# A change to a kernel

A Trainium2 kernel in raw Bass. Each change is traced through the code before it is run; then its result is given, and at the end why.

## The inputs

From the reference program:

~~~python
kernel_name = 'mk_flamingo_gated_d1_seqx_r8_338a50'
~~~

The reference program's inputs, by name, type and shape:

~~~text
x: float32 [128, 64, 128]
ctx_1024: float32 [128, 64, 128]
mask_1x1xSxS2_ff0: float32 [1, 1, 64, 64]
mask_BxS2_ik0: int32 [128, 64]
g_xattn: float32 [1]
g_ffn: float32 [1]
L0_xattn_Wq: float32 [128, 128]
L0_xattn_bq: float32 [128]
L0_xattn_Wk: float32 [128, 128]
L0_xattn_bk: float32 [128]
L0_xattn_Wv: float32 [128, 128]
L0_xattn_bv: float32 [128]
L0_xattn_Wo: float32 [128, 128]
L0_xattn_bo: float32 [128]
L0_ffn_router_w: float32 [128, 8]
L0_ffn_router_b: float32 [8]
L0_ffn_w1: float32 [8, 128, 512]
L0_ffn_b1: float32 [8, 512]
L0_ffn_gate: float32 [8, 512]
L0_ffn_w2: float32 [8, 512, 128]
L0_ffn_b2: float32 [8, 128]
L0_ffn_sw1: float32 [128, 256]
L0_ffn_sb1: float32 [256]
L0_ffn_sgate: float32 [256]
L0_ffn_sw2: float32 [256, 128]
L0_ffn_sb2: float32 [128]
L0_ffn_shared_weight: float32 []
L0_ffn_ln_g: float32 [128]
L0_ffn_ln_b: float32 [128]
~~~

## The kernel

This version passes the check below. Parts that the changes do not touch are left out, as marked.

~~~python
from contextlib import ExitStack
import numpy as np
import concourse.bass as bass
from concourse import mybir
from concourse.alu_op_type import AluOpType as ALU
ACT = mybir.ActivationFunctionType
F32 = mybir.dt.float32
BF16 = mybir.dt.bfloat16
I32 = mybir.dt.int32
F32R = mybir.dt.float32r
X = mybir.AxisListType.X
P = 128
D = 128
H = 16
DK = D // H
# ... lines 16 to 18 left out
E = 8
F = 512
FS = 256
QT = 4
QW = QT * D
VS = 48
ROW = D + 2
SL = 256
# ... lines 27 to 34 left out
C_JM = C_TRI + P
# ... lines 36 to 40 left out
def split(ve, done, high, low, x):
    sem, then = done
    ve.tensor_copy(high, x).then_inc(sem, 1)
    then()
    ve.tensor_tensor(low, x, high.bitcast(F32), ALU.subtract).then_inc(sem, 1)
def product(pe, out, a, b):
    (ah, al), (bh, bl) = a, b
    pe.matmul(out, ah, bh, start=True, stop=False)
    pe.matmul(out, ah, bl, start=False, stop=False)
    return pe.matmul(out, al, bh, start=False, stop=True)
# ... lines 51 to 65 left out
def bass_kernel(nc, a, out):
    NT = a["x"].shape[0] // 2
    TOK = NT * P
# ... lines 69 to 77 left out
def wait_alone(eng, s, value, passed):
    eng.wait_ge(s, value)
    eng.sem_inc(passed, 1)
def tools(nc, ctx):
    def sb(name, shape, dt=F32):
        return ctx.enter_context(nc.sbuf_tensor(name, shape, dt))
    def sem(name):
        return ctx.enter_context(nc.semaphore(name))
# ... lines 86 to 88 left out
def shared_memory(nc, ctx, NT):
    sb, sem = tools(nc, ctx)
    m = Shared()
    m.x_all = sb("x_all", [P, NT * D])
    m.xn2T = sb("xn2T", [P, NT * D])
    m.weight = sb("weight", [P, NT, 2])
    m.cst = sb("cst", [P, C_TOKEN + NT + steps_listed(NT)])
    m.gates = sb("gates", [P, 4])
    m.count = sb("count", [P, E])
# ... lines 98 to 100 left out
    m.sw1 = sb("sw1", [P, FS])
    m.sw2 = sb("sw2", [P, FS // P, D])
    m.scols = sb("scols", [P, 3, FS // P])
    m.sb2_row = sb("sb2_row", [P, D])
    m.ln_row = sb("ln_row", [P, 2, D])
    m.shared_in = sem("shared_in")
    m.banks = [ctx.enter_context(nc.psum_tensor(f"bank{i}", [P, 512], F32)) for i in range(8)]
# ... lines 108 to 113 left out
def attention(nc, a, NT, lists, m):
    NQ = NT // QT
    x_all, xn2T, weight, cst, gates, count = m.x_all, m.xn2T, m.weight, m.cst, m.gates, m.count
    xn2, slots, scattered, banks = m.xn2, m.slots, m.scattered, m.banks
# ... lines 118 to 120 left out
    with ExitStack() as ctx:
        sb, sem = tools(nc, ctx)
# ... lines 123 to 139 left out
        keep = sb("keep", [P, QW])
# ... lines 141 to 200 left out
        def need(eng, s, item, per=1, k=None, total=NT, apart=False):
# ... lines 202 to 207 left out
            if apart and not isinstance(item, int):
                wait_alone(eng, s, item * per + k, passed)
            else:
                eng.wait_ge(s, item * per + k)
# ... lines 212 to 225 left out
        block = ctx.enter_context(nc.Block())
        @block.sync
        def _(sp):
            sp.dma_start(cst[:, :], a["consts"]).then_inc(const_in, 16)
            for t, n in ((w_att, "w_att"), (srcm, "src_mask"), (router, "router"), (cols[:, 0:3], "b_att")):
                sp.dma_start(t if n == "b_att" else t[:], a[n]).then_inc(const_in, 16)
            sp.dma_start(bo_tmp[:, :], a["bo"].unsqueeze(0).broadcast_to([P, D])).then_inc(const_in, 16)
            sp.dma_start(gates[:, 0:3], a["gates"].unsqueeze(0).broadcast_to([P, 3])).then_inc(const_in, 16)
            def load(q, par):
                need(sp, cT_done, q - 2, total=NQ)
                need(sp, mask_ready, q - 2, total=NQ)
                need(sp, keep_ready, q - 2, total=NQ)
                rows = bass.ds(q * QW, QW)
                done = quad_in[par]
                sp.dma_start(x_all[:, cols_of(q * QT, QT)].rearrange("p (t d) -> p t d", t=QT),
                             x_rows[rows, :].rearrange("(t p) d -> p t d", p=P)).then_inc(done, 16)
                sp.dma_start(ctx_in[:, par, :].rearrange("p (t d) -> p t d", t=QT),
                             c_rows[rows, :].rearrange("(t p) d -> p t d", p=P)).then_inc(done, 16)
                pads = pad_mask[bass.ds(q * 2 * QT, 2 * QT), :]
                for b in range(2):
                    src = pads.rearrange("(t b) k -> b t k", b=2)[b:b + 1].broadcast_to([S, QT, S])
                    sp.dma_start(pad_q[b * S:(b + 1) * S, par], src).then_inc(done, 16)
                sp.dma_start(pad_k[:, par].rearrange("p (b k) -> p b k", k=S),
                             pads.unsqueeze(0).broadcast_to([P, 2 * QT, S])).then_inc(done, 16)
            load(0, 0)
            load(1, 1)
            if NQ // 2 > 1:
                with sp.Fori(1, NQ // 2) as j:
                    load(j * 2, 0)
                    load(j * 2 + 1, 1)
            sp.dma_start(m.sw1[:, :], a["sw1"]).then_inc(m.shared_in, 16)
            for i, n in enumerate(("sgate", "sb1")):
                sp.dma_start(m.scols[:, i, :], a[n]).then_inc(m.shared_in, 16)
            sp.dma_start(m.sw2[:, :, :], a["sw2"].rearrange("(c f) d -> f c d", f=P)).then_inc(m.shared_in, 16)
            sp.dma_start(m.sb2_row[:, :], a["sb2"].unsqueeze(0).broadcast_to([P, D])).then_inc(m.shared_in, 16)
            for i, n in enumerate(("ln_g", "ln_b")):
                sp.dma_start(m.ln_row[:, i, :], a[n].unsqueeze(0).broadcast_to([P, D])).then_inc(m.shared_in, 16)
        LOADS = 5
        CONSTS = 16 * 7
        def quad_loaded(eng, j, par, dq, apart=False):
# ... lines 266 to 269 left out
        def _(pe):
# ... lines 271 to 390 left out
        def _(ve):
            ve.wait_ge(const_in, CONSTS)
            ve.tensor_copy(tri_bf[:, :], cst[:, C_TRI:C_TRI + P]).then_inc(setup_dve, 1)
            ve.tensor_copy(count[:, :], cst[:, C_BASE:C_BASE + E]).then_inc(setup_dve, 1)
            ve.tensor_scalar(cols[:, 3:4], cols[:, 0:1], float(DK) ** -0.5, None, ALU.mult).then_inc(setup_dve, 1)
            ve.tensor_copy(bv_mat[:, :], cols[:, 2:3].broadcast_to([P, P])).then_inc(setup_dve, 1)
            ve.wait_ge(setup_pe, 1)
            ve.wait_ge(setup_act, 1)
            ve.tensor_tensor(bo_tmp[:, :], att_ps[:, 0:D], bo_tmp[:, :], ALU.add).then_inc(setup_dve, 1)
            ve.wait_ge(setup_dve, 5)
            ve.tensor_scalar(bo_row[:, :], bo_tmp[:, :], gates[:, 0:1], None, ALU.mult).then_inc(setup_dve, 1)
# ... lines 402 to 406 left out
            ve.tensor_scalar(gates[:, 2:3], gates[:, 2:3], 1.0, None, ALU.add).then_inc(setup_dve, 1)
            ve.wait_ge(setup_dve, 10)
            ve.reciprocal(gates[:, 2:3], gates[:, 2:3]).then_inc(setup_dve, 1)
# ... lines 410 to 425 left out
            def add_mask(n, u, par, q, h):
# ... lines 427 to 430 left out
                ve.tensor_tensor(prob[:, u, h * 512:(h + 1) * 512].rearrange("p (h k) -> p h k", k=S),
                                 sc_ps[h][:, :].rearrange("p (h k) -> p h k", k=S),
                                 mask[:, par, u, :].unsqueeze(1).broadcast_to([P, H // 2, S]),
                                 ALU.add).then_inc(masked, 1)
# ... lines 435 to 438 left out
            def add_out(n, u, q):
                need(ve, wo_done, n)
                need(ve, xb_ready, q, total=NQ)
                xs = x_all[:, cols_of(n)]
                ve.scalar_tensor_tensor(out=xs, in0=out_ps[:, 0:D], scalar=gates[:, 0:1], in1=xs,
                                        op0=ALU.mult, op1=ALU.add).then_inc(x2_ready, 1)
            def out_stats(n, u):
                need(ve, x2_ready, n, apart=True)
                ve.bn_stats(st2[:, u, :], x_all[:, cols_of(n)]).then_inc(stats2, 1)
            def in_stats(j, par, q, dq):
                quad_loaded(ve, j, par, dq, apart=True)
                for t in range(QT):
                    ve.bn_stats(st1[:, t, :], x_all[:, cols_of((q + dq) * QT + t)]).then_inc(stats1, 1)
# ... lines 452 to 519 left out
            def route_b(i, q, par):
# ... lines 521 to 528 left out
                elif i == 1:
                    ve.tensor_scalar(s2, p2, 1.0, None, ALU.add).then_inc(rb_step, 1)
                elif i == 2:
                    need(ve, pref_copied, q, per=2, k=1, total=NQ)
                    ve.tensor_tensor(count[:, :], out_ps[:, P + QT * E:P + (QT + 1) * E], count[:, :],
                                     ALU.add).then_inc(pref_copied, 1)
# ... lines 535 to 540 left out
                elif i == 5:
# ... lines 542 to 546 left out
                    ve.tensor_reduce(slotf[:, :, 1], rt[:, 1], X, ALU.add).then_inc(rb_step, 1)
# ... lines 548 to 554 left out
            def keys(q):
# ... lines 556 to 558 left out
                ve.scalar_tensor_tensor(out=kT[:, :], in0=fb_ps[:, :], scalar=cols[:, 1:2], in1=keep[:, :],
                                        op0=ALU.add, op1=ALU.mult).then_inc(kT_ready, 1)
# ... lines 561 to 608 left out
        def _(ac):
            ac.wait_ge(const_in, CONSTS)
            ac.activation(gates[:, 0:2], gates[:, 0:2], ACT.Tanh).then_inc(setup_act, 1)
            ac.activation(gates[:, 2:3], gates[:, 2:3], ACT.Exp, scale=-1.0).then_inc(setup_act, 1)
            ac.wait_ge(setup_dve, 9)
            ac.wait_ge(setup_pool, 3)
            def step(j):
                for v in range(2 * QT):
# ... lines 617 to 619 left out
                    if u == 3 and exists(q + 2, NQ):
                        need(ac, ln_step, q + 2, per=LN_STEPS, total=NQ + 4)
                        need(ac, xT_done, q + 1, total=NQ)
                        for t in range(QT):
                            ac.activation(xn[:, t * P:(t + 1) * P], x_all[:, cols_of((q + 2) * QT + t)], ACT.Identity,
                                          bias=ln_s[:, t:t + 1], scale=ln_r[:, t:t + 1]).then_inc(xn_ready, 1)
# ... lines 626 to 647 left out
                    if u == 1 and exists(q - 2, NQ):
                        need(ac, ln_step, q + 2, per=LN_STEPS, total=NQ + 4)
                        need(ac, scattered[par], j - 2, per=16 * 2 * QT, total=NQ // 2)
                        for t in range(QT):
                            ac.activation(xn2[:, par, t, 0:D], x_all[:, cols_of((q - 2) * QT + t)], ACT.Identity,
                                          bias=ln_s[:, QT + t:QT + t + 1], scale=ln_r[:, QT + t:QT + t + 1])\
                              .then_inc(xn2_ready, 1)
                    if u == 1 and exists(q + 1, NQ):
                        need(ac, q_done, q + 1, total=NQ)
                        for g in range(NG):
                            r = slice(32 * g, 32 * g + 32)
                            ac.activation(qg[r, 1 - par, g, :], fa_ps[r, :], ACT.Identity, bias=cols[r, 3:4],
                                          scale=float(DK) ** -0.5).then_inc(q_ready, 1)
                    if u == 2 and exists(q - 2, NQ):
                        need(ac, lg_done, q - 2, total=NQ)
                        ac.activation(LT[:, :], fb_ps[:, 0:P], ACT.Identity, bias=rb).then_inc(LT_ready, 1)
                        ac.dma_start(xn2T[:, cols_of((q - 2) * QT, QT)], x2T[:, par, :]).then_inc(x2T_kept[par], 16)
                    if u == 2 and exists(q + 1, NQ):
                        need(ac, kT_ready, q + 1, total=NQ)
                        for i in range(HG):
                            dst = kbd[:, 1 - par, :, i, :]
                            ac.activation(dst, kT[:, :].rearrange("p (b k) -> p b k", k=S), ACT.Copy,
                                          scale=cst[:, C_JM + i:C_JM + i + 1]).then_inc(k_ready, 1)
# ... lines 671 to 682 left out
        def _(po):
            po.memset(qg[:, :, :, :], 0.0).then_inc(setup_pool, 1)
            po.memset(vb[:, :, :, :, :], 0.0).then_inc(setup_pool, 1)
            po.memset(ones_bf[:, :], 1.0).then_inc(setup_pool, 1)
            po.memset(head_ones[:, :], 0.0).then_inc(setup_pool, 1)
            po.wait_ge(setup_pool, 4)
            for c in range(2):
                po.memset(head_ones[c * S:(c + 1) * S, 16 + DK * c:16 + DK * c + DK], 1.0).then_inc(setup_pool, 1)
            po.wait_ge(setup_pool, 6)
            po.wait_ge(const_in, CONSTS)
            po.wait_ge(setup_dve, 9)
# ... lines 694 to 696 left out
            def step(j):
                for v in range(2 * QT):
# ... lines 699 to 701 left out
                    if exists(n, NT):
                        need(po, maxed, n)
                        ps = prob[:, u, :].rearrange("p (h k) -> p h k", k=S)
                        po.tensor_tensor(ps, ps, mx[:, u, :].unsqueeze(2).broadcast_to([P, H, S]),
                                         ALU.subtract).then_inc(subbed, 1)
                    if u == 0 and exists(q + 1, NQ):
                        p2 = quad_loaded(po, j, par, 1)
                        need(po, kT_ready, q, total=NQ, apart=True)
                        po.tensor_scalar(keep[:, :], pad_k[:, p2, :], 0, 0.0, ALU.is_equal, ALU.is_equal).then_inc(keep_ready, 1)
                        po.tensor_scalar(mask[:, p2], pad_q[:, p2], 0, NEG, ALU.is_equal, ALU.mult).then_inc(mask_tmp, 1)
                        need(po, mask_tmp, q + 1, total=NQ)
                        po.tensor_tensor(mask[:, p2], mask[:, p2], srcm[:, :].unsqueeze(1).broadcast_to([P, QT, S]),
                                         ALU.add).then_inc(mask_ready, 1)
                        need(po, xn_ready, q + 1, per=QT, total=NQ, apart=True)
                        xs = x_all[:, cols_of((q + 1) * QT, QT)].rearrange("p (t d) -> p t d", t=QT)
                        po.tensor_tensor(xs, xs, bo_row[:, :].unsqueeze(1).broadcast_to([P, QT, D]),
                                         ALU.add).then_inc(xb_ready, 1)
# ... lines 719 to 721 left out
                        scatter(q - 3, 1 - par, range(2, 5))
                    if u == 3 and exists(q - 3, NQ - 2):
                        scatter(q - 3, 1 - par, range(5, 8))
            loop(po, step, J0, J1)
def experts(nc, a, NT, REGION, lists, results, m):
# ... lines 727 to 742 stand in the diff
        b1g_c = sb("b1g_c", [P, FC, E])
        b2_row = sb("b2_row", [P, E, D])
        pad_rows = sb("pad_rows", [P, E + 1, 2, ROW])
        tf = sb("tf", [P, 4, E])
        trips = sb("trips", [P, E], I32)
# ... lines 748 to 754 left out
        meta = sb("meta", [P, 2, 2, 2])
        b2_now = sb("b2_now", [P, 2, D])
        destf = sb("destf", [P, 2, 2])
        dest = sb("dest", [P, 2, 2, 1], I32)
        rT = sb("rT", [P, 2, 2, SL])
# ... lines 760 to 787 stand in the diff
            return eng.value_load(expert_of[0:1, bass.ds(t, 1)], min_val=0, max_val=E - 1)
        block = ctx.enter_context(nc.Block())
        @block.sync
        def _(sp):
            sp.dma_start(gate_c[:, :, :], a["gate"]).then_inc(biases_in, 16)
            sp.dma_start(b1g_c[:, :, :], a["b1"]).then_inc(biases_in, 16)
            sp.dma_start(b2_row[:, :, 0:D], a["b2"].unsqueeze(0).broadcast_to([P, E, D])).then_inc(biases_in, 16)
            sp.wait_ge(table_ready, 1)
            sp.wait_ge(pads_ready, 2)
            for e in range(E):
                at = sp.value_load(ends[0:1, e:e + 1], min_val=e * REGION, max_val=e * REGION + TOK)
                sp.dma_start(lists[bass.ds(at, SL), :].rearrange("(t p) d -> p t d", p=P), pad_rows[:, e])\
                  .then_inc(pads_in, 16)
            for i in range(3):
                sp.dma_start(lists[E * REGION + i * SL:E * REGION + (i + 1) * SL, :]
                             .rearrange("(t p) d -> p t d", p=P), pad_rows[:, E]).then_inc(pads_in, 16)
            sp.wait_ge(pads_in, 16 * (E + 3))
            for i in range(2):
                sp.wait_ge(m.scattered[i], 16 * 2 * QT * (NQ // 2))
            def load(t, par, wait=True):
                at = sp.value_load(row_of[0:1, bass.ds(t, 1)], min_val=0, max_val=E * REGION + 2 * SL)
                if wait:
                    sp.wait_ge(turned, t - 1)
                    sp.wait_ge(meta_read, t - 1)
                sp.dma_start(rows[:, par], lists[bass.ds(at, SL), :].rearrange("(t p) d -> p t d", p=P))\
                  .then_inc(rows_in[par], 16)
            load(0, 0, False)
            load(1, 1, False)
            iterations(sp, lambda t, par, i: load(t + 2, par))
            n = sp.value_load(pairs[0:1, 0:1], min_val=TOK // SL, max_val=(T - 3) // 2)
            for i in range(2):
                wait_apart(sp, rows_in[i], n * 16 + 16)
                wait_apart(sp, sent[i], n * 32)
# ... lines 821 to 855 stand in the diff
                    pe.wait_ge(rT_ready, t * 2 - 2)
                for h in range(2):
                    last = pe.transpose(t_ps[par][:, h * P:(h + 1) * P], rows[:, par, h, 0:D], ident)
                last.then_inc(turned, 1)
            def first_layer(t, par):
                pe.wait_ge(rT_ready, t * 2 + 2)
                pe.wait_ge(w1_ready, t + 1)
                if not isinstance(t, int) or t >= 2:
                    pe.wait_ge(gelued, (t - 1) * FC)
                for c in range(FC):
                    last = product(pe, h_ps[par][c // 2][:, (c % 2) * SL:(c % 2 + 1) * SL],
                                   [w1_now[:, par, i, c * P:(c + 1) * P].bitcast(F32R) for i in range(2)],
                                   [rT[:, par, i, :].bitcast(F32R) for i in range(2)])
                    if c % 2:
                        last.then_inc(h_done, 1)
            def second_layer(t, par, e):
                if not isinstance(t, int) or t >= 2:
                    pe.wait_ge(y_ready, t - 1)
                for h in range(2):
                    for c in range(FC):
                        if h == 0:
                            pe.wait_ge(gelued, t * FC + c + 1)
                        last = pe.matmul(y_ps[par][:, h * D:(h + 1) * D], hT[:, par, c, h * P:(h + 1) * P],
                                      w2[:, bass.ds(e, 1), c, :].rearrange("p a d -> p (a d)"),
                                      start=(c == 0), stop=(c == FC - 1))
# ... lines 881 to 891 stand in the diff
                second_layer(t, par, expert(pe, t))
            iterations(pe, body)
        @block.scalar
        def _(ac):
            halves = [slice(k * E // 2, (k + 1) * E // 2) for k in range(2)]
            for es in halves:
# ... lines 898 to 917 stand in the diff
                if not isinstance(t, int) or t >= 2:
                    ac.wait_ge(y_done, t - 1)
                for c in range(FC):
                    if c == 2:
                        if not isinstance(t, int) or t >= 2:
                            ac.wait_ge(y_ready, t - 1)
                        ac.activation(b2_now[:, par, :], b2_row[:, bass.ds(e, 1), :].rearrange("p a d -> p (a d)"),
                                      ACT.Copy).then_inc(b2_ready, 1)
                    if c % 2 == 0:
                        ac.wait_ge(h_done, t * HB + c // 2 + 1)
                    ac.activation(hT[:, par, c, :], h_ps[par][c // 2][:, (c % 2) * SL:(c % 2 + 1) * SL], ACT.Gelu,
                                  bias=b1g_c[:, c, bass.ds(e, 1)], scale=gate_c[:, c, bass.ds(e, 1)])\
                      .then_inc(gelued, 1)
            iterations(ac, body)
# ... lines 932 to 952 stand in the diff
              .then_inc(shared_scaled, 1)
            steps = [0]
            def then(ins):
                steps[0] += 1
                ins.then_inc(plan_step, 1)
                ve.wait_ge(plan_step, steps[0])
            n, cum, gap = tf[:, 0], tf[:, 1], tf[:, 2]
            def table(part):
                if part == 0:
                    then(ve.tensor_tensor(n, count[:, :], cst[:, C_BASE:C_BASE + E], ALU.subtract))
                    then(ve.tensor_scalar(n, n, float(SL - 1), None, ALU.add))
                    then(ve.tensor_copy(trips[:, :], n))
                    then(ve.tensor_scalar(trips[:, :], trips[:, :], SL.bit_length() - 1, None,
                                          ALU.logical_shift_right))
                    then(ve.tensor_copy(cum, trips[:, :]))
                    then(ve.tensor_scalar(gap, cum, -float(SL), float(REGION), ALU.mult, ALU.add))
                elif part == 1:
                    for e in range(1, E):
                        then(ve.tensor_tensor(cum[:, e:e + 1], cum[:, e - 1:e], cum[:, e:e + 1], ALU.add))
                elif part == 2:
                    then(ve.tensor_tensor(begun[:, :, :],
                                          cst[:, C_TOKEN + NT:C_TOKEN + NT + T].unsqueeze(2).broadcast_to([P, T, E]),
                                          cum.unsqueeze(1).broadcast_to([P, T, E]), ALU.is_ge))
                    then(ve.tensor_reduce(step_f[:, 0], begun[:, :, :], X, ALU.add))
                    then(ve.tensor_scalar(expert_of[:, :], step_f[:, 0], float(E - 1), None, ALU.min))
                else:
                    then(ve.tensor_tensor(begun[:, :, :], begun[:, :, :], gap.unsqueeze(1).broadcast_to([P, T, E]),
                                          ALU.mult))
                    then(ve.tensor_reduce(step_f[:, 1], begun[:, :, :], X, ALU.add))
                    then(ve.scalar_tensor_tensor(out=row_of[:, :], in0=cst[:, C_TOKEN + NT:C_TOKEN + NT + T],
                                                 scalar=float(SL), in1=step_f[:, 1], op0=ALU.mult, op1=ALU.add))
                    then(ve.tensor_scalar(tf[:, 3, 0:1], cum[:, E - 1:E], 1.0, None, ALU.add))
# ... lines 985 to 1010 stand in the diff
                if not isinstance(t, int) or t >= 2:
                    ve.wait_ge(dest_ready, t - 1)
                ve.tensor_copy(meta[:, par], rows[:, par, :, D:ROW]).then_inc(meta_read, 1)
            def take_rows(t, par):
                ve.wait_ge(turned, t + 1)
                if not isinstance(t, int) or t >= 2:
                    ve.wait_ge(h_done, (t - 1) * HB)
                split(ve, (rT_ready, lambda: ve.wait_ge(rT_ready, t * 2 + 1)), rT[:, par, 0, :].bitcast(F32R),
                      rT[:, par, 1, :].bitcast(F32R), t_ps[par][:, 0:SL])
            def take_weights(t, par):
                e = expert(ve, t)
                if not isinstance(t, int) or t >= 2:
                    wait_apart(ve, h_done, (t - 1) * HB)
                ve.tensor_copy(w1_now[:, par, :, :].rearrange("p i f -> p (i f)").bitcast(F32R),
                               w1[:, bass.ds(e, 1), :, :].rearrange("p a i f -> p (a i f)").bitcast(F32R))\
                  .then_inc(w1_ready, 1)
            def take_dest(t, par, i):
                wait_apart(ve, meta_read, t + 1)
                ve.tensor_scalar(destf[:, par], meta[:, par, :, 0], step_f[:, 0, bass.ds(t, 1)], -float(TOK),
                                 ALU.is_equal, ALU.mult).then_inc(destf_ready, 1)
                if not isinstance(i, int) or i >= 1:
                    ve.wait_ge(sent[par], i * 32)
                wait_apart(ve, destf_ready, t + 1)
                ve.tensor_tensor(dest[:, par, :, 0], destf[:, par], meta[:, par, :, 1], ALU.add).then_inc(dest_ready, 1)
            ve.wait_ge(table_ready, 1)
# ... lines 1036 to 1042 stand in the diff
            take_weights(2, 0)
            def body(t, par, i):
                take_rows(t + 2, par)
                take_weights(t + 3, 1 - par)
                take_dest(t, par, i)
                ve.wait_ge(b2_ready, t + 1)
                ve.wait_ge(y_done, t + 1)
# ... lines 1050 to 1056 stand in the diff
                scatter_rows(po, lists, m, par, range(2 * QT))
            po.memset(pad_rows[:, :, :, :], 0.0).then_inc(pads_ready, 1)
            po.wait_ge(pads_ready, 1)
            po.memset(pad_rows[:, :, :, D:D + 1], -1.0)
            for e in range(E + 1):
                for h in range(2):
# ... lines 1063 to 1075 stand in the diff
                wait_apart(po, y_ready, t + 1)
                for h in range(2):
                    po.indirect_dma_start(results[:, :], bass.IndirectOffsetOnAxis(ap=dest[:, par, h, :], axis=0),
                                          y[:, par, h, :], None).then_inc(sent[par], 16)
            iterations(po, body)
def combine(nc, a, NT, results, out, m):
    GT = 2 * QT
    GW = GT * D
# ... lines 1084 to 1090 stand in the diff
        yin = sb("yin", [P, 2, 2, GT, D])
        second = sb("second", [P, 2, GT, D])
        acc = sb("acc", [P, 3, GT, D])
        normed = sb("normed", [P, 2, GT, D])
        st = sb("st", [P, 2, GT, 6])
        mv = sb("mv3", [P, GT, 2])
        tmp = sb("tmp", [P, 3, GT])
# ... lines 1098 to 1103 stand in the diff
        stored = [sem(f"stored{i}") for i in range(2)]
        N_STEPS = 14
        A_STEPS = GT + 1
        block = ctx.enter_context(nc.Block())
        def parts(g):
            return [(0, GT)] if g < NGR - 1 else [(0, H), (H, GT)]
        @block.sync
        def _(sp):
            def load(g):
                if g >= 2:
                    sp.wait_ge(acc_step, (g - 1) * A_STEPS)
                for k in range(2):
                    sp.dma_start(yin[:, g % 2, k], results[g * GW + k * TOK:g * GW + k * TOK + GW, :]
# ... lines 1117 to 1122 stand in the diff
                if t == 0:
# ... lines 1124 to 1132 stand in the diff
                ve.wait_ge(acc_step, g * A_STEPS + GT)
                ve.tensor_tensor(acc[:, g % 3], acc[:, g % 3], second[:, g % 2], ALU.add).then_inc(acc_step, 1)
            def stats(g, t):
                if t == 0:
                    ve.wait_ge(acc_step, g * A_STEPS + A_STEPS)
                ve.bn_stats(st[:, g % 2, t, :], acc[:, g % 3, t, :]).then_inc(stat_step, 1)
            def norm(i, g):
# ... lines 1140 to 1144 left out
                if i == 0:
                    if g >= 2:
                        ve.wait_ge(scaled, (g - 1) * GT)
                    ve.wait_ge(stat_step, g * GT + GT)
                    for t in range(GT):
                        ins = ve.bn_aggr(mv[:, t, :], st[:, par, t, :])
                elif i == 1:
                    ins = ve.tensor_scalar(v, mv[:, :, 1], EPS, None, ALU.add)
# ... lines 1153 to 1166 left out
            def finish(g):
                for i, (lo, hi) in enumerate(parts(g)):
                    ve.wait_ge(scaled, g * GT + hi)
# ... lines 1170 to 1175 left out
                    ve.tensor_tensor(res[:, g % 2, lo:hi], res[:, g % 2, lo:hi],
                                     x_all[:, (g * GT + lo) * D:(g * GT + hi) * D].rearrange("p (t d) -> p t d", d=D),
                                     ALU.add).then_inc(res_step, 1)
# ... lines 1179 to 1190 left out
            for i in range(N_STEPS):
                norm(i, NGR - 1)
            finish(NGR - 2)
            finish(NGR - 1)
        @block.scalar
        def _(ac):
            def weigh(g):
                ac.wait_ge(y_in[g % 2], (g // 2) * 32 + 32)
                if g >= 2:
                    ac.wait_ge(acc_step, (g - 1) * A_STEPS)
                for t in range(GT):
                    ac.activation(second[:, g % 2, t, :], yin[:, g % 2, 1, t, :], ACT.Copy,
                                  scale=weight[:, g * GT + t, 1:2]).then_inc(weighed, 1)
            def scale(g):
                ac.wait_ge(n_step, g * N_STEPS + N_STEPS)
                if g >= 2:
                    ac.wait_ge(res_step, (g - 1) * 2)
                for t in range(GT):
                    ac.activation(normed[:, g % 2, t, :], acc[:, g % 3, t, :], ACT.Identity, bias=rr[:, g % 2, 1, t:t + 1],
                                  scale=rr[:, g % 2, 0, t:t + 1]).then_inc(scaled, 1)
            def store(g):
                for i, (lo, hi) in enumerate(parts(g)):
# ... lines 1213 to 1221 stand in the diff
                if g + 2 < NGR:
                    weigh(g + 2)
            store(NGR - 1)
            for i in range(2):
                ac.wait_ge(stored[i], 8 * NGR + 16 * i)
def build_inputs(inputs):
# ... lines 1228 to 1235 left out
    f32["gates"] = np.concatenate([g["g_xattn"], g["g_ffn"], g["L0_ffn_shared_weight"].reshape(1)])
# ... lines 1237 to 1241 left out
    for n in ("w1", "b1", "gate", "w2", "b2", "sw1", "sb1", "sgate", "sw2", "sb2", "ln_g", "ln_b"):
# ... lines 1243 to 1260 left out
~~~

## The check

Each version is built for the chip and then run in the instruction-level simulator with its race detector on. The run must end, and the outputs must be finite and agree with the reference within bounds. A version can fail by a data race, a semaphore race, a deadlock, NaN or inf, wrong values, a read of memory that it has not written, or a refusal by the build. The simulator fills memory that was never written with NaN and refuses most reads of bytes that still belong to an earlier tile.

## Change 1, to the kernel above

~~~diff
--- before.py
+++ after.py
@@ -727,16 +727,12 @@
     TOK = NT * P
     NQ = NT // QT
     FC = F // P
-    SC = FS // P
     HB = FC * SL // 512
     T = steps_listed(NT)
-    xn2T, cst, gates, count, banks = m.xn2T, m.cst, m.gates, m.count, m.banks
-    sw1, sw2, scols, sb2_row, shared_in = m.sw1, m.sw2, m.scols, m.sb2_row, m.shared_in
+    cst, gates, count, banks = m.cst, m.gates, m.count, m.banks
+    sw2, scols, sb2_row, shared_in = m.sw2, m.scols, m.sb2_row, m.shared_in
     with ExitStack() as ctx:
         sb, sem = tools(nc, ctx)
-        hs = sb("hs", [P, 2, SC, QW])
-        sw1_hl = sb("sw1_hl", [P, 2, FS])
-        xs_hl = sb("xs_hl", [P, 2, 2, QW])
         w1 = sb("w1", [P, E, 2, F])
         w2 = sb("w2", [P, E, FC, D])
         gate_c = sb("gate_c", [P, FC, E])
@@ -760,28 +756,28 @@
         w1_now = sb("w1_now", [P, 2, 2, F])
         hT = sb("hT", [P, 2, FC, SL])
         y = sb("y", [P, 2, 2, D])
-        sh_ps, sy_ps = [banks[0:2], banks[2:4]], banks[4:6]
         h_ps, y_ps, t_ps = [banks[0:2], banks[2:4]], banks[4:6], banks[6:8]
         biases_in, w1_in, w2_in = sem("biases_in"), sem("w1_in"), sem("w2_in")
         shared_scaled, biases_ready = sem("shared_scaled"), sem("biases_ready")
-        sh_done, sh_gelued, sy_done, kept = (sem(n) for n in ("sh_done", "sh_gelued", "sy_done", "kept"))
         plan_step, pads_ready, pads_in, table_ready = (sem(n) for n in ("plan_step", "pads_ready", "pads_in", "table_ready"))
         rows_in = [sem(f"rows_in{i}") for i in range(2)]
         meta_read, turned, rT_ready = (sem(n) for n in ("meta_read", "rows_turned", "rT_ready"))
         h_done, gelued, y_done, y_ready = (sem(n) for n in ("h_done", "gelued", "y_done", "y_ready"))
         destf_ready, dest_ready, w1_ready, b2_ready = (sem(n) for n in ("destf_ready", "dest_ready", "w1_ready", "b2_ready"))
-        w_split, sw1_split, xs_split = sem("w_split"), sem("sw1_split"), sem("xs_split")
+        w_split = sem("w_split")
         sent = [sem(f"sent{i}") for i in range(2)]
-        biased = sem("biased")
         passed = sem("e_passed")
         SHARED_IN = 16 * 7
+        HEAD = 8
+        assert HEAD // 2 < TOK // SL
         def wait_apart(eng, s, value):
             wait_alone(eng, s, value, passed)
-        def iterations(eng, body):
+        def iterations(eng, body, head=1):
             n = eng.value_load(pairs[0:1, 0:1], min_val=TOK // SL, max_val=(T - 3) // 2)
-            body(0, 0, 0)
-            body(1, 1, 0)
-            with eng.Fori(1, n) as i:
+            for i in range(head):
+                body(i * 2, 0, i)
+                body(i * 2 + 1, 1, i)
+            with eng.Fori(head, n) as i:
                 body(i * 2, 0, i)
                 body(i * 2 + 1, 1, i)
         def expert(eng, t):
@@ -821,35 +817,6 @@
         @block.tensor
         def _(pe):
             ident = cst[:, C_ID:C_ID + P]
-            def hidden(q, par):
-                for c in range(SC):
-                    if not isinstance(q, int) or q >= 2:
-                        pe.wait_ge(sh_gelued, (q - 2) * SC + c + 1)
-                    if c == 0:
-                        pe.wait_ge(xs_split, q * 2 + 2)
-                    product(pe, sh_ps[par][c][:, :],
-                            [sw1_hl[:, i, c * P:(c + 1) * P].bitcast(F32R) for i in range(2)],
-                            [xs_hl[:, par, i, :].bitcast(F32R) for i in range(2)]).then_inc(sh_done, 1)
-            def second(q, par):
-                pe.wait_ge(sh_gelued, q * SC + SC)
-                if not isinstance(q, int) or q >= 2:
-                    pe.wait_ge(kept, q - 1)
-                for t in range(QT):
-                    for c in range(SC):
-                        last = pe.matmul(sy_ps[par][:, t * D:(t + 1) * D], hs[:, par, c, t * P:(t + 1) * P],
-                                      sw2[:, c, :], start=(c == 0), stop=(c == SC - 1))
-                last.then_inc(sy_done, 1)
-            pe.wait_ge(shared_in, SHARED_IN)
-            pe.wait_ge(sw1_split, 2)
-            hidden(0, 0)
-            hidden(1, 1)
-            pe.wait_ge(shared_scaled, 3)
-            second(0, 0)
-            with pe.Fori(1, NQ // 2) as j:
-                hidden(j * 2, 0)
-                second(j * 2 - 1, 1)
-                hidden(j * 2 + 1, 1)
-                second(j * 2, 0)
             def turn(t, par, i):
                 pe.wait_ge(rows_in[par], i * 16 + 16)
                 if not isinstance(t, int) or t >= 2:
@@ -881,11 +848,8 @@
                 last.then_inc(y_done, 1)
             for t in range(2):
                 turn(t, t, 0)
-            second(NQ - 1, 1)
-            pe.wait_ge(sh_gelued, NQ * SC)
             first_layer(0, 0)
             pe.wait_ge(w2_in, 32)
-            pe.wait_ge(kept, NQ)
             def body(t, par, i):
                 first_layer(t + 1, 1 - par)
                 turn(t + 2, par, i + 1)
@@ -898,20 +862,7 @@
                 ac.dma_start(w1[:, es, 1, :], a["w1"][es].rearrange("e d f -> d e f")).then_inc(w1_in, 16)
             for es in halves:
                 ac.dma_start(w2[:, es], a["w2"][es].rearrange("e (c f) d -> f e c d", f=P)).then_inc(w2_in, 16)
-            ac.wait_ge(shared_scaled, 1)
-            def shared_gelu(q, par):
-                for c in range(SC):
-                    if c == 0 and (not isinstance(q, int) or q >= 2):
-                        ac.wait_ge(sy_done, q - 1)
-                    ac.wait_ge(sh_done, q * SC + c + 1)
-                    ac.activation(hs[:, par, c, :], sh_ps[par][c][:, :], ACT.Gelu, bias=scols[:, 2, c:c + 1],
-                                  scale=scols[:, 0, c:c + 1]).then_inc(sh_gelued, 1)
-            shared_gelu(0, 0)
-            shared_gelu(1, 1)
-            with ac.Fori(1, NQ // 2) as j:
-                shared_gelu(j * 2, 0)
-                shared_gelu(j * 2 + 1, 1)
-            ac.wait_ge(biases_ready, 1)
+            ac.wait_ge(biases_ready, 2)
             ac.wait_ge(table_ready, 1)
             def body(t, par, i):
                 e = expert(ac, t)
@@ -932,21 +883,7 @@
         @block.vector
         def _(ve):
             ve.wait_ge(shared_in, SHARED_IN)
-            def split_tokens(q, par):
-                if not isinstance(q, int) or q >= 2:
-                    wait_apart(ve, sh_done, (q - 1) * SC)
-                split(ve, (xs_split, lambda: wait_apart(ve, xs_split, q * 2 + 1)), xs_hl[:, par, 0, :].bitcast(F32R),
-                      xs_hl[:, par, 1, :].bitcast(F32R), xn2T[:, bass.ds(q * QW, QW)])
-            def keep(q, par):
-                ve.wait_ge(sy_done, q + 1)
-                out = xn2T[:, bass.ds(q * QW, QW)].rearrange("p (t d) -> p t d", d=D)
-                ve.tensor_tensor(out, sy_ps[par][:, :].rearrange("p (t d) -> p t d", d=D),
-                                 sb2_row[:, :].unsqueeze(1).broadcast_to([P, QT, D]), ALU.add).then_inc(kept, 1)
-            split(ve, (sw1_split, lambda: ve.wait_ge(sw1_split, 1)), sw1_hl[:, 0, :].bitcast(F32R),
-                  sw1_hl[:, 1, :].bitcast(F32R), sw1[:, :])
-            split_tokens(0, 0)
             ve.tensor_tensor(scols[:, 2, :], scols[:, 0, :], scols[:, 1, :], ALU.mult).then_inc(shared_scaled, 1)
-            split_tokens(1, 1)
             ve.tensor_scalar(sw2[:, :, :], sw2[:, :, :], gates[:, 2:3], None, ALU.mult).then_inc(shared_scaled, 1)
             ve.tensor_scalar(sb2_row[:, :], sb2_row[:, :], gates[:, 2:3], None, ALU.mult).then_inc(shared_scaled, 1)
             ve.tensor_scalar(m.ln_row[:, :, :], m.ln_row[:, :, :], gates[:, 1:2], None, ALU.mult)\
@@ -985,26 +922,17 @@
                     then(ve.tensor_copy(pairs[:, :], tf[:, 3, 0:1]))
                     then(ve.tensor_scalar(pairs[:, :], pairs[:, :], 1, None, ALU.logical_shift_right))
                     ve.tensor_copy(ends[:, :], count[:, :]).then_inc(table_ready, 1)
-            for q in range(4):
-                table(q)
-                split_tokens(q + 2, q % 2)
-                keep(q, q % 2)
+            for part in range(4):
+                table(part)
             ve.wait_ge(biases_in, 48)
             ve.tensor_tensor(b1g_c[:, :, :], b1g_c[:, :, :], gate_c[:, :, :], ALU.mult).then_inc(biases_ready, 1)
-            first = max(4, NQ - 2 - E)
-            for q in range(4, first):
-                split_tokens(q + 2, q % 2)
-                keep(q, q % 2)
-            ve.wait_ge(w1_in, 32)
-            es = 0
-            for q in range(first, NQ - 1):
-                if q + 2 < NQ:
-                    split_tokens(q + 2, q % 2)
-                keep(q, q % 2)
-                while es < E and (q == NQ - 2 or es * (NQ - 2 - first) < E * (q + 1 - first)):
-                    split(ve, (w_split, lambda: ve.wait_ge(w_split, es * 2 + 1)), w1[:, es, 0, :].bitcast(F32R),
-                          w1[:, es, 1, :].bitcast(F32R), w1[:, es, 1, :])
-                    es += 1
+            ve.wait_ge(shared_scaled, 4)
+            ve.tensor_tensor(b2_row[:, :, :], b2_row[:, :, :], sb2_row[:, :].unsqueeze(1).broadcast_to([P, E, D]),
+                             ALU.add).then_inc(biases_ready, 1)
+            for es in range(E):
+                ve.wait_ge(w1_in, 16 + 16 * (2 * es // E))
+                split(ve, (w_split, lambda: ve.wait_ge(w_split, es * 2 + 1)), w1[:, es, 0, :].bitcast(F32R),
+                      w1[:, es, 1, :].bitcast(F32R), w1[:, es, 1, :])
             ve.wait_ge(w_split, 2 * E)
             def take_meta(t, par, i):
                 ve.wait_ge(rows_in[par], i * 16 + 16)
@@ -1036,7 +964,6 @@
             take_weights(0, 0)
             take_rows(0, 0)
             take_weights(1, 1)
-            keep(NQ - 1, 1)
             for t in range(2):
                 take_meta(t, t, 0)
             take_rows(1, 1)
@@ -1050,7 +977,13 @@
                 ve.tensor_tensor(y[:, par], y_ps[par][:, 0:2 * D].rearrange("p (h d) -> p h d", d=D),
                                  b2_now[:, par, 0:D].unsqueeze(1).broadcast_to([P, 2, D]), ALU.add).then_inc(y_ready, 1)
                 take_meta(t + 2, par, i + 1)
-            iterations(ve, body)
+                if isinstance(t, int) and t < HEAD:
+                    for q in range(t * NQ // HEAD, (t + 1) * NQ // HEAD):
+                        add_bias(q)
+            def add_bias(q):
+                xs = m.x_all[:, q * QW:(q + 1) * QW].rearrange("p (t d) -> p t d", t=QT)
+                ve.tensor_tensor(xs, xs, m.ln_row[:, 1, :].unsqueeze(1).broadcast_to([P, QT, D]), ALU.add)
+            iterations(ve, body, HEAD // 2)
         @block.gpsimd
         def _(po):
             for par in range(2):
@@ -1063,13 +996,6 @@
                     last = po.tensor_scalar(pad_rows[:, e, h, D + 1:ROW], cst[:, C_PART:C_PART + 1],
                                             float(2 * TOK + e * SL + h * P), None, ALU.add)
             last.then_inc(pads_ready, 1)
-            po.wait_ge(shared_scaled, 4)
-            def add_bias(q):
-                xs = m.x_all[:, bass.ds(q * QW, QW)].rearrange("p (t d) -> p t d", t=QT)
-                po.tensor_tensor(xs, xs, m.ln_row[:, 1, :].unsqueeze(1).broadcast_to([P, QT, D]), ALU.add)\
-                  .then_inc(biased, 1)
-            with po.Fori(0, NQ) as q:
-                add_bias(q)
             po.wait_ge(table_ready, 1)
             def body(t, par, i):
                 po.wait_ge(dest_ready, t + 1)
@@ -1084,7 +1010,9 @@
     H = GT // 2
     NGR = NT // GT
     TOK = NT * P
-    x_all, shared, weight, ln_row = m.x_all, m.xn2T, m.weight, m.ln_row
+    SC = FS // P
+    x_all, xn2T, weight, ln_row = m.x_all, m.xn2T, m.weight, m.ln_row
+    sw1, sw2, scols, banks = m.sw1, m.sw2, m.scols, m.banks
     out_rows = out.rearrange("b s d -> (b s) d")
     with ExitStack() as ctx:
         sb, sem = tools(nc, ctx)
@@ -1098,6 +1026,9 @@
         tmi = sb("tmi", [P, GT], I32)
         rr = sb("rr", [P, 2, 2, GT])
         res = sb("res", [P, 2, GT, D])
+        hs = sb("hs", [P, 2, SC, QW])
+        sh_ps, sy_ps = [banks[0:2], banks[2:4]], banks[4:8]
+        sh_done, sh_gelued, sy_done = (sem("c_" + n) for n in ("sh_done", "sh_gelued", "sy_done"))
         y_in = [sem(f"y_in{i}") for i in range(2)]
         weighed, acc_step, stat_step, n_step, scaled, res_step = (
             sem("c_" + n) for n in ("weighed", "acc_step", "stat_step", "n_step", "scaled", "res_step"))
@@ -1117,6 +1048,28 @@
                                  .rearrange("(t p) d -> p t d", p=P)).then_inc(y_in[g % 2], 16)
             for g in range(NGR):
                 load(g)
+        @block.tensor
+        def _(pe):
+            def hidden(q):
+                for c in range(SC):
+                    if q >= 2:
+                        pe.wait_ge(sh_gelued, (q - 2) * SC + c + 1)
+                    pe.matmul(sh_ps[q % 2][c][:, :], sw1[:, c * P:(c + 1) * P], xn2T[:, q * QW:(q + 1) * QW],
+                              start=True, stop=True).then_inc(sh_done, 1)
+            def shared(q):
+                pe.wait_ge(sh_gelued, q * SC + SC)
+                if q >= 4:
+                    pe.wait_ge(acc_step, (q - 4) // 2 * A_STEPS + (q % 2 + 1) * QT)
+                for t in range(QT):
+                    for c in range(SC):
+                        last = pe.matmul(sy_ps[q % 4][:, t * D:(t + 1) * D], hs[:, q % 2, c, t * P:(t + 1) * P],
+                                         sw2[:, c, :], start=(c == 0), stop=(c == SC - 1))
+                last.then_inc(sy_done, 1)
+            hidden(0)
+            for q in range(NGR * 2):
+                if q + 1 < NGR * 2:
+                    hidden(q + 1)
+                shared(q)
         @block.vector
         def _(ve):
             def share(g, t):
@@ -1124,9 +1077,11 @@
                     ve.wait_ge(y_in[g % 2], (g // 2) * 32 + 32)
                     if g >= 3:
                         ve.wait_ge(scaled, (g - 2) * GT)
+                if t % QT == 0:
+                    ve.wait_ge(sy_done, g * 2 + t // QT + 1)
                 ve.scalar_tensor_tensor(out=acc[:, g % 3, t, :], in0=yin[:, g % 2, 0, t, :],
                                         scalar=weight[:, g * GT + t, 0:1],
-                                        in1=shared[:, (g * GT + t) * D:(g * GT + t + 1) * D],
+                                        in1=sy_ps[(g * 2 + t // QT) % 4][:, t % QT * D:(t % QT + 1) * D],
                                         op0=ALU.mult, op1=ALU.add).then_inc(acc_step, 1)
             def add_second(g):
                 ve.wait_ge(weighed, g * GT + GT)
@@ -1213,9 +1168,21 @@
                     ac.wait_ge(res_step, g * 2 + 2 * i + 2)
                     ac.dma_start(out_rows[g * GW + lo * P:g * GW + hi * P, :].rearrange("(t p) d -> p t d", p=P),
                                  res[:, g % 2, lo:hi]).then_inc(stored[g % 2], 16)
-            weigh(0)
-            weigh(1)
+            def gelu(q):
+                if q >= 2:
+                    ac.wait_ge(sy_done, q - 1)
+                for c in range(SC):
+                    ac.wait_ge(sh_done, q * SC + c + 1)
+                    ac.activation(hs[:, q % 2, c, :], sh_ps[q % 2][c][:, :], ACT.Gelu, bias=scols[:, 2, c:c + 1],
+                                  scale=scols[:, 0, c:c + 1]).then_inc(sh_gelued, 1)
+            for g in range(2):
+                gelu(g * 2)
+                gelu(g * 2 + 1)
+                weigh(g)
             for g in range(NGR):
+                if g + 2 < NGR:
+                    gelu(g * 2 + 4)
+                    gelu(g * 2 + 5)
                 scale(g)
                 if g >= 1:
                     store(g - 1)
~~~

### Trace

1. The hunks in order.
 - `experts` head: drops `hs`, `sw1_hl`, `xs_hl`, the `xn2T` and `sw1` names, `sh_ps`/`sy_ps` and their semaphores. Adds `HEAD = 8`, and `iterations` unrolls `head` trips.
 - PE: drops `hidden`/`second` and the waits on `shared_in`, `sw1_split`, `shared_scaled`, `sh_gelued`, `kept`.
 - ACT: drops `shared_gelu` and `wait_ge(shared_scaled, 1)`; `biases_ready` is now awaited at 2.
 - DVE: drops `split_tokens` and `keep`; adds sb2_row into `b2_row`, splits w1 by halves, and places `add_bias` in the unrolled head.
 - Pool: drops `add_bias`, `biased` and the wait on `shared_scaled`.
 - `combine`: new PE block on banks 0-7, `gelu` on ACT, `share` reads PSUM, new `hs`.

2. Mathematics of the bias move. Before, `xn2T` held shared output plus gated sb2, added once per token. Now gated `sb2_row` is added to every expert's `b2_row`. Each token sums two expert outputs, weighted by `weight[..., 0:1]` and `weight[..., 1:2]`. The sum equals w0*(y0+sb2)+w1*(y1+sb2), right only if w0+w1 = 1. `weight` is written in left-out lines. Is there any scaling by a gate? The gates: index 0 xattn, 1 ffn, 2 shared; gates[2] becomes sigmoid and scales sw2 and sb2. The ffn gate multiplies ln_row. Nothing printed scales the expert outputs, and the change leaves the writer of `weight` alone. Top-2 renormalised weights would give 1. The printed lines do not settle this; the `normed` layer norm follows the sum, so a mismatch would only reach the result through sb2.

3. Does `b2_row` reach its reader after the add? DVE increments `biases_ready` to 1 after b1g, then to 2 after b2_row. ACT waits for 2 before any body, and `b2_now` copies come later. DVE waits for `biases_in` 48 (three DMAs) and `shared_scaled` 4 first. The increments of `shared_scaled` are scols, sw2, sb2_row, ln_row: four. The shape [P,E,D] with `sb2_row.unsqueeze(1)` is legal. This closes.

4. The scols multiply stands after `ve.wait_ge(shared_in, SHARED_IN)`, 16*7: sw1, two scols, sw2, sb2_row, two ln_row make seven DMAs. `gates` was written in `attention`, and each phase has its own `nc.Block()`. Did the old code wait for gates? No, it read `gates[:, 2:3]` in the same way. The block boundary carries that order.

5. w1 split: `wait_ge(w1_in, 16 + 16 * (2 * es // E))`. With E=8: es 0-3 gives 16, es 4-7 gives 32. ACT issues `ac.dma_start(w1[:, es, 1, :], ...)` twice on one semaphore. Can 16 be met without the first DMA being complete? The second DMA is issued with no wait after the first. The Trainium skill's DMA page says that two DMAs in flight sharing one semaphore let a wait for 16 pass before the first has landed, because the second's early completions fill the count. Is there any wait between the two? The printed loop runs
 `for es in halves: ac.dma_start(w1[:, es, 1, :], ...).then_inc(w1_in, 16)`
 once for each half, and lines 896-897 show `halves` and the `for`. The hunk header at 898 has this line as its first context, directly after `for es in halves:`. So both DMAs are issued back to back, on one semaphore.

6. Compare other shared DMA semaphores. `const_in`, `biases_in` (48), `pads_in` and `w2_in` (32) all wait for totals. `quad_in[par]` and `rows_in[par]` are split by parity, one load in flight each, since `load(t+2)` waits for `turned` t-1 and `meta_read`, which follow the earlier rows. The waits on `shared_in` use the total. The old code waited `w1_in, 32` before any split. So the value 16 is the only partial wait on a semaphore with two outstanding DMAs.

7. What follows at es=0: `split` reads `w1[:, 0, 1, :]` with DVE while DMA 1 may be unlanded. Could earlier waits cover it? The DVE waits before it are `shared_in`, `plan_step`, `biases_in` 48, `shared_scaled` and `w_split`. `biases_in` comes from SP DMAs, which say nothing of the ACT DMAs. Nothing orders DMA 1 with the read except `w1_in` >= 16, which DMA 2's increments can help meet. A race detector for semaphores would report a wait that different increments can meet.

8. Does the kernel elsewhere show the pattern passing? In `combine`, `y_in[g % 2]` takes two DMAs per g and is awaited at (g//2)*32+32; g+2 waits on `acc_step` before issue, so this is a total again. In `stored[i]`, final waits of 8*NGR+16*i, with `parts` giving two stores for the last g: the totals are 16*NGR/2 for i=0 and +16 for i=1. Also totals. In `sent[par]`, two scatters, awaited at i*32. So the passing kernel keeps strictly to totals, and step 5 stands alone.

9. `iterations` with HEAD: `assert HEAD // 2 < TOK // SL`, and DVE's min n is TOK//SL, so `Fori(4, n)` has at least one trip. Bodies on other engines keep head=1. Counts by t are unchanged. In trip i=0, `take_dest(t, par, i)` skips `sent`; for i=1..3 it waits i*32. `take_rows(t+2)` waits `h_done` (t+1)*HB, fine. `expert(ve, t)` with a python int was used before. Could register pressure grow through the value loads? Not decidable from printed lines.

10. `add_bias` over t 0..7: q ranges t*NQ//8 to (t+1)*NQ//8, covering NQ once. It reads `ln_row` scaled by the same engine, with `shared_scaled` 4 awaited. After `attention`, `x_all` is read only by `add_bias` itself and in `combine`. It carries no increment; the block end is the same as for Pool's `memset` without one, though a semaphored instruction follows it. It also uses both SBUF inputs at partition 0. No fault.

11. PE in experts: `first_layer` needs `w1_ready`; `ident` is in `cst` from before. Banks 0-5 are no longer used by the shared part, so the dropped `kept` waits have no subject. `w2_in` 32 remains.

12. `combine` PE: `hidden` uses banks q%2*2+c, `shared` uses 4+q%4. For q>=4 it waits `acc_step` (q-4)//2*A_STEPS+(q%2+1)*QT: q=4 waits 4, q=5 waits 8, q=6 waits A_STEPS+4 = 13. These match group g=(q-4)//2's reads. hs[q%2] reuse: `gelu(q)` waits `sy_done` q-1. ACT at g=0: gelu(4) needs `sy_done` 3, and shared(2) is fed by gelu(2), done. gelu(5) needs `sy_done` 4: fine. gelu(6) needs 5, so shared(4), which needs `acc_step` 4, from share(0) on DVE. No cycle. fp32 matmul of sw1 and `xn2T` is legal, at N=512, one bank. `scalar_tensor_tensor` takes one PSUM input. `hs` adds 8 KiB in `combine`, where `xn2T` was already held; the total cannot be formed.

13. Weighing: the most certain fault on every schedule is the partial `w1_in` wait with two DMAs in flight. It comes early in `experts`, before anything in `combine`, and before value comparison. The weight sum of step 2 stays open but ranks below. The detector is forecast to report a wait that increments of either DMA can meet, hence a semaphore race.

Verdict before the run: it fails with a semaphore race (chance of passing: 10 in 100).

### Result

The version failed with a semaphore race.

~~~text
SemaphoreRace: DVE (I-7434) waits for semaphore $157 w1_in >= 16, which can be met by Activation (I-7117) (incremented it to 16) and also by Activation (I-7118) (incremented it to 32): on hardware the wait may pass after either.
~~~

## Trying a fix

Steps 5 to 7 found it: DVE's `ve.wait_ge(w1_in, 16 + 16 * (2 * es // E))` asks for 16 while Activation I-7117 and I-7118, the two back-to-back half loads, both raise `w1_in`. Each half needs its own semaphore; waiting for 32 would lose the split by halves.

~~~diff
--- before.py
+++ after.py
@@ -758,5 +758,6 @@
         y = sb("y", [P, 2, 2, D])
         h_ps, y_ps, t_ps = [banks[0:2], banks[2:4]], banks[4:6], banks[6:8]
-        biases_in, w1_in, w2_in = sem("biases_in"), sem("w1_in"), sem("w2_in")
+        biases_in, w2_in = sem("biases_in"), sem("w2_in")
+        w1_in = [sem(f"w1_in{i}") for i in range(2)]
         shared_scaled, biases_ready = sem("shared_scaled"), sem("biases_ready")
         plan_step, pads_ready, pads_in, table_ready = (sem(n) for n in ("plan_step", "pads_ready", "pads_in", "table_ready"))
@@ -859,6 +860,6 @@
         def _(ac):
             halves = [slice(k * E // 2, (k + 1) * E // 2) for k in range(2)]
-            for es in halves:
-                ac.dma_start(w1[:, es, 1, :], a["w1"][es].rearrange("e d f -> d e f")).then_inc(w1_in, 16)
+            for es, done in zip(halves, w1_in):
+                ac.dma_start(w1[:, es, 1, :], a["w1"][es].rearrange("e d f -> d e f")).then_inc(done, 16)
             for es in halves:
                 ac.dma_start(w2[:, es], a["w2"][es].rearrange("e (c f) d -> f e c d", f=P)).then_inc(w2_in, 16)
@@ -931,5 +932,5 @@
                              ALU.add).then_inc(biases_ready, 1)
             for es in range(E):
-                ve.wait_ge(w1_in, 16 + 16 * (2 * es // E))
+                ve.wait_ge(w1_in[2 * es // E], 16)
                 split(ve, (w_split, lambda: ve.wait_ge(w_split, es * 2 + 1)), w1[:, es, 0, :].bitcast(F32R),
                       w1[:, es, 1, :].bitcast(F32R), w1[:, es, 1, :])
~~~

With `E = 8`, experts 0 to 3 wait for the first load's own 16 and experts 4 to 7 for the second's, so each wait has one source and covers the bytes that `split` reads. One more semaphore is taken. A hidden fault could still show: the weights may not sum to one, or the new blocks in `combine` may race. The counts there were followed and close, so a pass is likely. Chance of passing: 80 in 100.

The patched version passed the check.

The pass confirms that one semaphore per half removes the ambiguous wait, though the patched version was not run on a chip. The patch cures the fault: 16 on each list entry can come from one DMA only. It gives up no overlap between the halves, costs one more semaphore and leaves the rest of the change as it was. `w2_in` also takes two DMAs, but PE awaits their total of 32, so it needs no mending.

## Why change 1 failed

The rule comes from the Trainium skill's DMA page: a DMA's semaphore counts engines that finish independently, so two DMAs in flight on one semaphore can together bring it to 16 before either of them has landed. Before the change DVE waited for 32, which needs both transfers. By the same page the fault is real on a chip too: `split` could read weights that had not all arrived. The failing version was not run on a chip.

The trace in hindsight. Step 5 decided it, and step 7 found no other wait that covers the first DMA. Step 6 has a false aside: "`load(t+2)` waits for `turned` t-1". The code is `load(t, ...)` waiting `turned, t - 1`, so `load(t + 2)` waits for t+1; the parity argument holds with that value. Step 7 also lists `w_split` among the waits before the read at es=0, but `split` awaits it only after its first `tensor_copy` has read `w1[:, 0, 1, :]`; the conclusion stands without it.

Step 2 left the sum of the two weights open because their writer is left out. The patched version keeps the `b2_row` addition and passed, so that doubt is settled within the check's bounds. Step 9's register doubt is settled for the build in the same way.

To carry over. When a wait for the total of several DMAs is split into earlier partial waits, check whether those DMAs are in flight together on one semaphore. A partial count does not say which of them has landed.
